# A change to a kernel

A Trainium2 kernel in raw Bass. Each change is traced through the code before it is run; then its result is given, and at the end why.

## The inputs

From the reference program:

~~~python
kernel_name = 'mk_seq_preln_d1_jaxref_r8_a8cc95'
~~~

The reference program's inputs, by name, type and shape:

~~~text
L0_attn_x: float32 [1, 2048, 256]
L0_attn_w_qkv: float32 [384, 256]
L0_attn_w_proj: float32 [256, 256]
L0_attn_q_gain: float32 [16]
L0_ffn_w_router: float32 [256, 8]
L0_ffn_w1: float32 [8, 256, 176]
L0_ffn_w2: float32 [8, 176, 256]
L0_ffn_w3: float32 [8, 256, 176]
L0_ffn_ws1: float32 [256, 352]
L0_ffn_ws2: float32 [352, 256]
L0_ffn_ws3: float32 [256, 352]
~~~

## The kernel

This version passes the check below. Parts that the changes do not touch are left out, as marked.

~~~python
from contextlib import ExitStack
import numpy as np
import concourse.bass as bass
from concourse import mybir
ALU = mybir.AluOpType
ACT = mybir.ActivationFunctionType
AX = mybir.AxisListType.X
F32 = mybir.dt.float32
F32R = mybir.dt.float32r
BF16 = mybir.dt.bfloat16
I32 = mybir.dt.int32
P = 128
T = 2048
D = 256
KD = D // P
NT = T // P
CH = 512
TPC = CH // P
NC = T // CH
NH, NKV, HD = 16, 4, 16
HPG = NH // NKV
# ... lines 22 to 28 stand in the diff
E, F, FS = 8, 176, 352
FH = F // 2
UP = 2 * F
SH = -(-FS // P)
FLAT = NC * SH
TILES = (2 * T - E) // P + E
NYO = 4
SPARE = TILES - 2 * T // P
ROWS = E * T + SPARE * P
PADS = 15
ID, WEIGHT = D, D + 1
ROW = D + 2
# ... lines 41 to 43 left out
SMALL_STEPS = 11
EXP_LOW, EXP_HIGH = -80.0, 70.0
NPB = 4
NSB = 3
LAG = 2
# ... lines 49 to 71 stand in the diff
    1: [("out", 1, 3)], 4: [("out", 0, 0)], 5: [("step", 0, 0)], 6: [("step", 1, 0)], 8: [("step", 2, 0)],
    9: [("step", 3, 0)], 12: [("out", 0, 1)], 14: [("step", 4, 0)], 15: [("step", 5, 0)], 16: [("step", 0, 1)],
# ... lines 74 to 80 left out
    (2, 0): [("step", 2, 3), ("step", 3, 3)], (4, 0): [("step", 4, 3), ("step", 5, 3)],
    (5, 0): [("step", 7, 2), ("step", 6, 3)], (6, 1): [("step", 7, 3)],
# ... lines 83 to 91 stand in the diff
FLAT_FIRST = (NC - 1) * SH
LOW_ON_DVE = range(4, FLAT)
def shared_rows(m):
    return P if m < SH - 1 else FS - (SH - 1) * P
def first_col(u):
    j, kt = UNITS[u]
    return max(0, kt - TPC * j) * P
def on_diagonal(u):
    j, kt = UNITS[u]
    return kt >= TPC * j
def build(nc, x, w_qkv, w_proj, q_gain, w_router, w1, w2, w3, ws1, ws2_in, ws3, rope_cos, rope_sin, out):
    x_t = x.rearrange("a (t p) d -> (a p) t d", p=P)
    out_t = out.rearrange("a (t p) d -> (a p) t d", p=P)
    with ExitStack() as ctx:
        def sb(name, shape, dt, where=ctx):
            return where.enter_context(nc.sbuf_tensor(name, shape, dt))
        def sem(name):
            return ctx.enter_context(nc.semaphore(name))
        ident = sb("ident", [P, P], F32)
# ... lines 111 to 124 left out
        sel_b = sb("sel_b", [P, TPC + 1, E], BF16)
# ... lines 126 to 136 left out
        sm = sb("sm", [P, 5, NT * HS], F32)
        x_aff = sb("x_aff", [P, 2, NT], F32)
        y_sb = sb("y_sb", [P, NT, D], F32)
        v_sb = sb("v_sb", [P, NT, VW], F32)
# ... lines 141 to 144 left out
        qk = sb("qk", [P, 2, PAIRS + 1, T], F32R, attn)
# ... lines 146 to 175 left out
        sb("hold_parity", [P, (PAIRS + 1) * T], F32)
        prep = ExitStack()
        qkv = sb("qkv", [P, NT, QKV], F32, prep)
# ... lines 179 to 187 stand in the diff
        parts = sb("parts", [P, NSPLIT, 2, PIECE_COLS], F32R, split)
        split.close()
        part1 = sb("part1", [P, QKV * D // P], BF16, prep)
        part2 = sb("part2", [P, QKV * D // P + QKV * D // P // GROUP], BF16, prep)
        xT_hi = sb("xT_hi", [P, 2, KD, CH], F32R, prep)
        xT_lo = sb("xT_lo", [P, 2, KD, CH], F32R, prep)
        tern = sb("tern", [P, 2, 3, D], BF16, prep)
        wload = sb("wload", [P, 2, 3, D], F32, prep)
        wb_proj = sb("wb_proj", [P, 2 * D], BF16, prep)
        cos_sb = sb("cos_sb", [P, NT, HD], F32, prep)
        sin_sb = sb("sin_sb", [P, NT, HD], F32, prep)
# ... lines 199 to 205 stand in the diff
        prep.close()
        x2T = sb("x2T", [P, NC, 2, KD, CH], F32R)
# ... lines 208 to 212 left out
        ws2 = sb("ws2", [P, 2, SH, D], F32R)
# ... lines 214 to 217 left out
        ps = ctx.enter_context(nc.psum_tensor("ps", [P, 8, CH], F32))
        O_BANK, X_BANK = 6, 7
# ... lines 220 to 223 left out
        ld_raw = [sem(f"ld_raw{i}") for i in range(NRAW)]
# ... lines 225 to 227 left out
        ld_ws = sem("ld_ws")
# ... lines 229 to 232 left out
        consts = sem("consts")
        small_done = sem("small_done")
# ... lines 235 to 240 left out
        ternT = sem("ternT")
        wT_ready = sem("wT_ready")
        aff_ready = sem("aff_ready")
        xn_ready = sem("xn_ready")
        xT_psum = sem("xT_psum")
        xT_hi_ready = sem("xT_hi_ready")
# ... lines 247 to 253 stand in the diff
        s_ready = sem("s_ready")
        exp_done = sem("exp_done")
# ... lines 256 to 266 left out
        zeroed = sem("zeroed")
        copied_pool = sem("copied_pool")
        copied_act = sem("copied_act")
        padded = sem("padded")
# ... lines 271 to 298 left out
        rows_d = nc.dram_tensor("rows_by_expert", (ROWS, ROW), F32, kind="Internal").ap()
        w13_d = nc.dram_tensor("w13_parts", (P, 2, KD, E, UP), F32, kind="Internal").ap()
        ws_d = nc.dram_tensor("ws_parts", (P, 2, KD, 2, FS), F32, kind="Internal").ap()
# ... lines 302 to 307 stand in the diff
            after_attention = use - X_LAST - len(ORDER) + uses(AFTER)
            return O_BANK if after_attention > 1 and after_attention % 2 == 0 else X_BANK
        def line(ap):
            return ap.rearrange("p t h d -> p (t h d)")
# ... lines 312 to 316 left out
        def pieces_of(n):
            kind, *at = PIECES[n]
            if kind == "shared":
                k, = at
                rows = slice(k * P, (k + 1) * P)
# ... lines 322 to 326 left out
            if kind == "up":
                w, k, half = at
# ... lines 329 to 349 left out
        def _(sp):
# ... lines 351 to 354 left out
            sp.dma_start(gain[:], q_gain.partition_broadcast(P)).then_inc(ld_small, 16)
            sp.dma_start(wr_f[:], w_router.rearrange("(k p) e -> p k e", p=P)).then_inc(ld_small, 16)
# ... lines 357 to 371 stand in the diff
                for r, at, shape, src, _ in pieces_of(n):
                    sp.dma_start(shaped(raw[0:r, n % NRAW, at:at + size_of(shape)], shape), src
                                 ).then_inc(ld_raw[n % NRAW], 16)
            def store_parts(n):
                sp.wait_ge(split_done, n + 1)
                for r, at, shape, _, to in pieces_of(n):
# ... lines 378 to 396 stand in the diff
            sp.dma_start(ws2[0:last_rows].bitcast(F32)[:, :, SH - 1], ws2_d[0:last_rows, :, SH - 1]).then_inc(ld_ws, 16)
            sp.wait_ge(x_free, step_use(3, 0))
            sp.dma_start(res[:], x_t[:, TPC:2 * TPC, :]).then_inc(ld_res, 16)
            for part in range(2):
                sp.dma_start(w13[:, part].bitcast(F32), w13_d[:, part]).then_inc(ld_w13, 16)
            for j in range(2, NC):
                sp.wait_ge(x_free, step_use(3, j - 1))
                sp.dma_start(res[:], x_t[:, j * TPC:(j + 1) * TPC, :]).then_inc(ld_res, 16)
            sp.wait_ge(pv_done, NPB + NU * NKV)
# ... lines 406 to 409 left out
            for i in range(TILES):
                row = nc.sync.value_load(tile_r[0:1, i:i + 1], min_val=0, max_val=ROWS - P)
# ... lines 412 to 414 left out
                sp.dma_start(xg[:, i % NXG, :], rows_d[bass.ds(row, P), :]).then_inc(ld_xg[i % NXG], 16)
# ... lines 416 to 426 left out
        def _(pool):
            nc.gpsimd.memset(ident[:], 0.0).then_inc(consts, 1)
# ... lines 429 to 440 stand in the diff
                                        pattern=[[-1, P]], channel_multiplier=1).then_inc(consts, 1)
            for t, keep in ((below, ALU.is_gt), (upto, ALU.is_ge)):
                nc.gpsimd.affine_select(out=t[:], in_=t[:], compare_op=keep, fill=0.0, base=0,
# ... lines 444 to 450 stand in the diff
                pool.wait_ge(consts, numbered + 2)
                nc.gpsimd.tensor_copy(to, ints[:, 0:n]).then_inc(consts, 1)
                pool.wait_ge(consts, numbered + 3)
                numbered += 2
            assert numbered == CONSTS - 2
            nc.gpsimd.tensor_copy(reach[:], bases[:]).then_inc(consts, 1)
            pool.wait_ge(ld_small, 64)
            steps = {"n": 0}
            def small(ins):
                steps["n"] += 1
                ins.then_inc(small_done, 1)
                pool.wait_ge(small_done, steps["n"])
            G = nc.gpsimd
            bound, minus, over = small_w[:, 0, :], small_w[:, 1, :], small_w[:, 2, :]
            small(G.tensor_scalar(bound, gain[:], float(HD), 0.0, ALU.mult, ALU.max))
            small(G.tensor_scalar(minus, gain[:], -float(HD), 0.0, ALU.mult, ALU.max))
            small(G.tensor_tensor(bound, bound, minus, ALU.add))
            small(G.tensor_scalar(over, bound, -2.0, (EXP_HIGH - EXP_LOW) / SCALE, ALU.mult, ALU.add))
# ... lines 469 to 479 stand in the diff
                    ins = nc.gpsimd.tensor_scalar(x_sb[:, t, :], x_sb[:, t, :], x_aff[:, 0, t:t + 1],
                                                  x_aff[:, 1, t:t + 1], ALU.mult, ALU.add)
                ins.then_inc(xn_ready, 1)
            def mask(g, u):
                pool.wait_ge(exp_done, NSB + 2 * NU * g + 2 * (u + 1))
                pool.sem_inc(pool_passed, 1)
                c0 = first_col(u)
                t = prob[:, u % NPB, :, c0:c0 + P]
                nc.gpsimd.affine_select(out=t, in_=t, compare_op=ALU.is_ge, fill=0.0, base=0,
                                        pattern=[[0, HPG], [1, P]], channel_multiplier=-1).then_inc(mask_done, 1)
            def split_piece(n):
                pool.wait_ge(ld_raw[n % NRAW], raw_loaded(n))
                if n >= NSPLIT:
                    pool.wait_ge(st_parts[n % NSPLIT], parts_stored(n - NSPLIT))
                for r, at, shape, _, _ in pieces_of(n):
                    a, hi, lo = (t[0:r, at:at + size_of(shape)] for t in (
                        raw[:, n % NRAW], parts[:, n % NSPLIT, 0], parts[:, n % NSPLIT, 1]))
                    nc.gpsimd.tensor_copy(hi, a).then_inc(split_step, 1)
# ... lines 498 to 522 left out
            def send_rows(j, part):
                if part == 0:
                    pool.wait_ge(padded, 16 * (ROWS // (PADS * P)))
# ... lines 526 to 552 left out
            def hidden_low(n):
# ... lines 554 to 557 left out
                nc.gpsimd.tensor_tensor(hid_lo[0:r, n % 2, :], hid[0:r, n % 2, :], hid_hi[0:r, n % 2, :].bitcast(F32),
                                        ALU.subtract).then_inc(hid_lo_pool, 1)
# ... lines 560 to 571 left out
        def _(act):
# ... lines 573 to 578 left out
            def high_part_x(c):
                act.wait_ge(xT_psum, c + 1)
# ... lines 581 to 583 left out
            def take_qkv(c):
                for t in range(TPC * c, TPC * (c + 1)):
                    act.wait_ge(qkv_psum, t + 1)
                    nc.scalar.copy(qkv[:, t, :], ps[:, 4 + t % 3, 0:QKV]).then_inc(qkv_ready, 1)
            def magnitude_and_sign(n, size):
                wb, mag, sign = weight_parts(n, size)
# ... lines 590 to 595 stand in the diff
            act.wait_ge(ternT, 1)
            nc.scalar.copy(wqT[:].rearrange("p k c -> p (k c)"), xb[:, 0:KD * QKV]).then_inc(wT_ready, 1)
            take_qkv(0)
            high_part_x(1)
# ... lines 600 to 605 stand in the diff
                c0 = first_col(u)
                for hf in range(2):
                    n = 2 * u + hf
                    act.wait_ge(s_ready, 2 * NU * g + n + 1)
                    if hf == 0:
                        act.wait_ge(pv_done, NU * g + u + 1)
                    b = 2 * (n % NSB)
                    nc.scalar.activation(prob[:, u % NPB, 2 * hf:2 * hf + 2, c0:CH], ps[:, b:b + 2, c0:CH],
                                         ACT.Exp, scale=SCALE).then_inc(exp_done, 1)
# ... lines 615 to 628 left out
                nc.scalar.activation(sc[:, 1], sc[:, 0], ACT.Exp, scale=-1.0).then_inc(score_ready, 1)
            def steps(events):
# ... lines 631 to 637 stand in the diff
                exps(NKV - 1, u)
                steps(LAST_GROUP.get(u - 2, ()))
# ... lines 640 to 655 left out
            act.wait_ge(pv_done, NPB + NU * NKV)
# ... lines 657 to 698 left out
        def _(dve):
            chain = {"n": 0, "base": 0}
            def link(ins):
                chain["n"] += 1
                ins.then_inc(vseq, 1)
                dve.wait_ge(vseq, chain["base"] + chain["n"])
# ... lines 705 to 721 left out
            def round_weights(n, rows):
                dve.wait_ge(ld_w[n], 16)
                wb, _, _ = weight_parts(n, rows * D)
                V.tensor_copy(wb, wload[:, n, 0:rows, :].rearrange("p r d -> p (r d)")).then_inc(wb_ready, 1)
            def group_scales(n, rows):
                gr, size = rows * D // GROUP, rows * D
# ... lines 728 to 735 left out
                link(V.tensor_single_scalar(low, scale_b, 257.0 / 512.0, ALU.mult))
            def ternary(n, rows):
# ... lines 738 to 744 stand in the diff
                    c = slice(g * GROUP, (g + 1) * GROUP)
                    ins = V.scalar_tensor_tensor(val[:, c], mag[:, c], low[:, g:g + 1], sign[:, c], ALU.is_gt, ALU.mult)
# ... lines 747 to 752 left out
                V.tensor_tensor(wt, wb, diff, ALU.add).then_inc(tern_ready, 1)
# ... lines 754 to 759 left out
            def affine_x(c0, c1):
                t0, t1 = TPC * c0, TPC * c1
# ... lines 762 to 776 left out
            group_scales(0, QKV // P)
            ternary(0, QKV // P)
            low_part_x(0)
# ... lines 780 to 841 stand in the diff
                              ).then_inc(v_ready, 1)
            def copy_output(g, j):
                dve.wait_ge(pv_done, NPB + NU * g + LAST_OF[j] + 1)
                V.tensor_copy(o_sb[:], ps[:, O_BANK, :]).then_inc(o_copied, 1)
            def take_output(g, j):
                next_use()
                o = ps[:, X_BANK, :].rearrange("p (t h d) -> p t h d", t=TPC, h=HPG)
                link(V.reciprocal(rec[:], o[:, :, :, HD]))
                for t in range(TPC):
                    ins = V.tensor_tensor(
                        y_sb[:, TPC * j + t, bass.ds(g * HPG * HD, HPG * HD)].rearrange("p (h d) -> p h d", d=HD),
                        o[:, t, :, 0:HD], rec[:, t, :].unsqueeze(2).broadcast_to([P, HPG, HD]), ALU.mult)
                ins.then_inc(x_free, 1)
            def output(g, j):
                copy_output(g, j)
# ... lines 857 to 903 stand in the diff
                take_output(g - 1, NC - 1)
                output(g, 0)
# ... lines 906 to 917 stand in the diff
            def rows_of(j):
                return y_sb[:, j * TPC:(j + 1) * TPC, :]
            RMS, LN = slice(TPC, 2 * TPC), slice(0, TPC)
            def row_stats(j, where):
                if where is RMS:
                    dve.wait_ge(x_free, X_LAST + ORDER.index(("out", 0, j)) + 1)
# ... lines 924 to 937 left out
            def low_part(n, j):
                bank = next_bank()
                if n < 2:
                    dve.wait_ge(yT_hi_ready, 2 * j + n + 1)
                    hi, lo = yT_hi[:, n, :], yT_lo[:, n, :]
                else:
                    dve.wait_ge(x2T_hi_ready, 2 * j + n - 3)
                    hi, lo = x2T_hi[j][:, n - 4, :], x2T_lo[j][:, n - 4, :]
                V.tensor_tensor(lo, ps[:, bank, :], hi.bitcast(F32), ALU.subtract).then_inc(x_free, 1)
            def add_residual(n, j):
# ... lines 948 to 950 left out
                t0 = 2 * (n - 2)
# ... lines 952 to 954 left out
                if n == 3:
                    link(ins)
                    dve.sem_inc(x_free, 1)
                else:
                    ins.then_inc(x_free, 1)
# ... lines 960 to 967 left out
            def logits(j):
# ... lines 969 to 971 left out
                dve.sem_inc(x_free, 1)
                dve.sem_inc(logit_ready, 1)
            def choose(j):
# ... lines 975 to 986 left out
                V.tensor_single_scalar(sel_b[:, 0:TPC, :], rank, 1.5, ALU.is_lt).then_inc(sel_ready, 1)
# ... lines 988 to 995 left out
            def place(j):
                bank = next_bank()
                got = ps[:, bank, 0:(TPC + 1) * E].rearrange("p (t e) -> p t e", e=E)
                at = sc[:, 3]
# ... lines 1000 to 1006 left out
                dve.sem_inc(x_free, 1)
            def list_tiles():
# ... lines 1009 to 1019 left out
                past = wide[:, 0:TILES * E].rearrange("p (i e) -> p i e", e=E)
# ... lines 1021 to 1037 left out
            def hidden_low(n):
# ... lines 1039 to 1041 left out
                V.tensor_tensor(hid_lo[0:r, n % 2, :], hid[0:r, n % 2, :], hid_hi[0:r, n % 2, :].bitcast(F32),
                                ALU.subtract).then_inc(hid_lo_dve, 1)
# ... lines 1044 to 1134 left out
            def tile_hidden(i):
                dve.wait_ge(sil2_ready, i + 1)
                V.scalar_tensor_tensor(hid2[:, i % 2, :], sil2[:, i % 2, :], xg[:, i % NXG, WEIGHT:WEIGHT + 1],
                                       ps[:, i % 2, F:UP], ALU.mult, ALU.mult).then_inc(hid2_ready, 1)
# ... lines 1139 to 1143 left out
            def tile_out(i):
# ... lines 1145 to 1147 left out
                V.tensor_tensor(yo[:, i % NYO, :], ps[:, 4 + i % 2, 0:D], yl[:, i % 2, :], ALU.add).then_inc(yo_ready, 1)
# ... lines 1149 to 1177 left out
        def _(pe):
            M = nc.tensor.matmul
            pe.sem_inc(exp_done, NSB)
            pe.sem_inc(pv_done, NPB)
            pe.sem_inc(o_copied, 1)
            pe.wait_ge(consts, CONSTS)
            def turn_ternary(n, rows):
                pe.wait_ge(tern_ready, n + 1)
                for k in range(KD):
                    for r in range(rows):
                        o = (k * rows + r) * P
                        ins = nc.tensor.transpose(xb[:, o:o + P], tern[:, n, r, k * P:(k + 1) * P], ident_b[:])
                return ins
            def turn_x(c):
                pe.wait_ge(xn_ready, c + 1)
                if c >= 2:
                    pe.wait_ge(xT_lo_ready, c - 1)
                for k in range(KD):
                    for t in range(TPC):
                        ins = nc.tensor.transpose(ps[:, 2 * (c % 2) + k, t * P:(t + 1) * P],
                                                  x_sb[:, TPC * c + t, k * P:(k + 1) * P], ident[:])
                ins.then_inc(xT_psum, 1)
            def project(c):
                pe.wait_ge(xT_hi_ready, c + 1)
                pe.wait_ge(xT_lo_ready, c + 1)
                if c == 0:
                    pe.wait_ge(wT_ready, 1)
                for t in range(TPC * c, TPC * (c + 1)):
                    if t >= 3:
                        pe.wait_ge(qkv_ready, t - 2)
                    n = 0
                    for part in (xT_hi, xT_lo):
                        for k in range(KD):
                            o = (t % TPC) * P
                            ins = M(ps[:, 4 + t % 3, 0:QKV], part[:, c % 2, k, o:o + P], wqT[:, k, :],
# ... lines 1213 to 1244 stand in the diff
                for hf in range(2):
# ... lines 1246 to 1253 stand in the diff
                    ins.then_inc(s_ready, 1)
            diagonal = [u for u in range(NU) if on_diagonal(u)]
            def times_values(g, u):
                j, kt = UNITS[u]
# ... lines 1258 to 1262 left out
                if on_diagonal(u):
                    pe.wait_ge(mask_done, len(diagonal) * g + diagonal.index(u) + 1)
                else:
                    pe.wait_ge(exp_done, NSB + 2 * NU * g + 2 * (u + 1))
# ... lines 1267 to 1281 left out
            def step(n, j):
# ... lines 1283 to 1286 left out
                pe.wait_ge(x_free, use - (2 if use > X_LAST + len(ORDER) - uses(AFTER) + 1 else 1))
                if n in (0, 1):
                    if n == 0:
                        pe.wait_ge(x_free, X_LAST + ORDER.index(("out", 0, j)) + 1)
                    turn_half(bank, y_sb[:, TPC * j:TPC * (j + 1), :], n)
                elif n in (2, 3):
                    if n == 2:
                        pe.wait_ge(x_free, step_use(1, j))
# ... lines 1295 to 1306 left out
                elif n == 6:
                    pe.wait_ge(x_free, step_use(5, j))
# ... lines 1309 to 1327 left out
            def exchange(g, schedule, q, parts_next):
                for kind, *args in schedule.get(q, ()):
                    if kind == "out":
# ... lines 1331 to 1340 stand in the diff
                        turn_ternary(1, D // P).then_inc(x_full, 1)
                    else:
                        step(*args)
            def attend(g, schedule, following, parts_next=None):
# ... lines 1345 to 1362 stand in the diff
            assert xuse["n"] == X_MID
            for g in range(1, NKV - 1):
                xuse["base"], xuse["n"] = X_MID + (g - 1) * uses(MID_GROUP), 0
                attend(g, MID_GROUP, True, NC + 1 + g)
# ... lines 1367 to 1370 left out
            def up(n):
                j, m = divmod(n, SH)
                r = shared_rows(m)
                if m == 0:
                    pe.wait_ge(x2T_hi_ready, 2 * j + 2)
                    pe.wait_ge(x_free, step_use(5, j))
# ... lines 1377 to 1379 left out
                for w, done, free in ((0, h1_ready, sil_ready), (1, h3_ready, hid_ready)):
# ... lines 1381 to 1388 left out
                    ins.then_inc(done, 1)
# ... lines 1390 to 1414 left out
            pe.wait_ge(exp_done, NSB + 2 * NU * NKV)
# ... lines 1416 to 1491 left out
def kernel(**inputs):
# ... lines 1493 to 1495 left out
    arrays, args = {}, {}
    def give(name, a):
        a = np.ascontiguousarray(a)
        arrays[f"in_{name}"] = a
        args[name] = nc.dram_tensor(f"in_{name}", a.shape, mybir.dt.from_np(a.dtype), kind="ExternalInput").ap()
    for name, key in _INS.items():
        give(name, inputs[key])
    cos, sin = rope_tables()
    give("rope_cos", cos)
    give("rope_sin", sin)
    args["out"] = nc.dram_tensor("out", (1, T, D), F32, kind="ExternalOutput").ap()
# ... lines 1507 to 1510 left out
~~~

## The check

Each version is built for the chip and then run in the instruction-level simulator with its race detector on. The run must end, and the outputs must be finite and agree with the reference within bounds. A version can fail by a data race, a semaphore race, a deadlock, NaN or inf, wrong values, a read of memory that it has not written, or a refusal by the build. The simulator fills memory that was never written with NaN and refuses most reads of bytes that still belong to an earlier tile.

## Change 1, to the kernel above

~~~diff
--- before.py
+++ after.py
@@ -22,7 +22,6 @@
 QKV = (NH + 2 * NKV) * HD
 HS = HPG + 1
 SLOT = 64
-KR = 3 * HD + 2
 PAIRS = HPG // 2
 VW = 32
 GROUP = 128
@@ -49,23 +48,23 @@
 UNITS = [(j, kt) for j in range(NC) for kt in range(TPC * (j + 1))]
 NU = len(UNITS)
 LAST_OF = [max(u for u, (c, _) in enumerate(UNITS) if c == j) for j in range(NC)]
-RPC = 3
-ROUNDS = RPC * NC
+ROUNDS = NC
+QKD = (HS + 1) * HD
+HI, LO = 0, 1
+Q_PARTS, K_PARTS = (HI, LO, HI), (HI, HI, LO)
+MOVES = 2 * len(Q_PARTS) + len(K_PARTS)
+K_BY_ACT = 2
 PIECES = [("shared", k) for k in range(KD)] + [("shared down",)]
 PIECES += [("up", w, k, half) for w in range(2) for k in range(KD) for half in range(2)]
 PIECES += [("down", h, pair) for h in range(2) for pair in range(E // 2)]
 PIECE_COLS = 3 * D
 NRAW, NSPLIT = 3, 2
-CONSTS = 25
+CONSTS = 24
 NXG = 8
-NEXT_ROUNDS = {26 + r: [("round", 1, r)] for r in range(ROUNDS - 2)}
-NEXT_ROUNDS[NU - 1] = [("round", 1, r) for r in (ROUNDS - 2, ROUNDS - 1)]
+NEXT_ROUNDS = {26 + 2 * r: [("round", 1, r)] for r in range(ROUNDS)}
 FIRST_GROUP = {
-    0: [("round", 0, 3)], 1: [("round", 0, 4), ("round", 0, 5)], 4: [("out", 0, 0)],
-    8: [("round", 0, 6), ("round", 0, 7)], 9: [("round", 0, 8)], 12: [("out", 0, 1)],
-    15: [("round", 0, 9)], 16: [("round", 0, 10)], 17: [("round", 0, 11)], 24: [("out", 0, 2)],
-    **{31 + r: [("round", 1, r)] for r in range(ROUNDS - 4)},
-    NU - 1: [("weights",)] + [("round", 1, r) for r in range(ROUNDS - 4, ROUNDS)],
+    0: [("round", 0, 1)], 4: [("out", 0, 0)], 8: [("round", 0, 2)], 12: [("out", 0, 1)], 16: [("round", 0, 3)],
+    24: [("out", 0, 2)], **{30 + 2 * r: [("round", 1, r)] for r in range(ROUNDS)}, NU - 1: [("weights",)],
 }
 MID_GROUP = {1: [("out", 1, 3)], 4: [("out", 0, 0)], 12: [("out", 0, 1)], 24: [("out", 0, 2)], **NEXT_ROUNDS}
 LAST_GROUP = {
@@ -83,9 +82,17 @@
 }
 def uses(schedule):
     return sum(len(v) for v in schedule.values())
-X_FIRST = RPC
+X_FIRST = 1
 X_MID = X_FIRST + uses(FIRST_GROUP)
 X_LAST = X_MID + (NKV - 2) * uses(MID_GROUP)
+def round_use(g, c):
+    if g == 0 and c == 0:
+        return 1
+    schedule, base = (FIRST_GROUP, X_FIRST) if g < 2 else (MID_GROUP, X_MID + (g - 2) * uses(MID_GROUP))
+    before = [v for u in sorted(schedule) for v in schedule[u]]
+    return base + before.index(("round", min(g, 1), c)) + 1
+def moved(g, c):
+    return 16 * (MOVES + (2 if c == 0 else 0)) * (g + 1) - (16 * len(K_PARTS) if c < K_BY_ACT else 0)
 ORDER = [v for u in sorted(LAST_GROUP) for v in LAST_GROUP[u]] + [v for u in sorted(AFTER) for v in AFTER[u]]
 EXP_AT = {19: 0, 31: 1}
 SPLIT_AT = {3: 1, 11: 3, 23: 6}
@@ -179,9 +186,9 @@
         over = ExitStack()
         x_sb = sb("x_sb", [P, NT, D], F32, over)
         over.close()
-        stack = sb("stack", [P, NT, 2 * (PAIRS + 1), SLOT], F32, prep)
+        qT = sb("qT", [P, 2, T], F32R, prep)
         wk_a = sb("wk_a", [P, NT, HS, HD], F32, prep)
-        wk_b = sb("wk_b", [P, NT, HS, HD], F32, prep)
+        wk_b = sb("wk_b", [P, NT, HS + 1, HD], F32, prep)
         wk_c = sb("wk_c", [P, NT, HS, HD], F32, prep)
         split = ExitStack()
         raw = sb("raw", [P, NRAW, PIECE_COLS], F32, split)
@@ -199,7 +206,8 @@
         gain = sb("gain", [P, NH], F32, prep)
         shift = sb("shift", [P, NH], F32, prep)
         small_w = sb("small_w", [P, 3, NH], F32, prep)
-        shift_parts = sb("shift_parts", [P, NH, 2], F32, prep)
+        shift_rows = sb("shift_rows", [P, NH, HD], F32, prep)
+        shT = sb("shT", [P, 2, P], F32R, prep)
         wqT = sb("wqT", [P, KD, QKV], F32R, prep)
         pads = sb("pads", [P, 1, ROW], F32, prep)
         pad_ids = sb("pad_ids", [P, ROWS // P, 1], I32, prep)
@@ -247,7 +255,13 @@
         xT_lo_ready = sem("xT_lo_ready")
         qkv_psum = sem("qkv_psum")
         qkv_ready = sem("qkv_ready")
-        stack_ready = sem("stack_ready")
+        rot_ready = sem("rot_ready")
+        shift_psum = sem("shift_psum")
+        shift_ready = sem("shift_ready")
+        ones_ready = sem("ones_ready")
+        hi_taken = sem("hi_taken")
+        ld_qk = [sem(f"ld_qk{c}") for c in range(NC)]
+        ld_first_k = [sem(f"ld_first_k{c}") for c in range(K_BY_ACT)]
         x_full = sem("x_full")
         x_free = sem("x_free")
         v_ready = sem("v_ready")
@@ -302,6 +316,18 @@
         ws2_d = nc.dram_tensor("ws2_parts", (P, 2, SH, D), F32, kind="Internal").ap()
         w2_d = nc.dram_tensor("w2_parts_d", (FH, 2, E, 2, D), F32, kind="Internal").ap()
         pair_d = nc.dram_tensor("pair_out", (2 * T + ROWS, D), F32, kind="Internal").ap()
+        qk_f, qT_f, shT_f = (t[:].bitcast(F32) for t in (qk, qT, shT))
+        def move_q(queue, g, c, hf, want, done):
+            cs = slice(c * CH, (c + 1) * CH)
+            for n, part in enumerate(Q_PARTS):
+                if part == want:
+                    queue.dma_start(qk_f[n:P:4, (g + 1) % 2, hf, cs],
+                                    qT_f[2 * HD * hf:2 * HD * (hf + 1), part, cs]).then_inc(done, 16)
+        def move_k(queue, g, c, want, done):
+            cs = slice(c * CH, (c + 1) * CH)
+            for n, part in enumerate(K_PARTS):
+                if part == want:
+                    queue.dma_start(qk_f[n:P:4, (g + 1) % 2, PAIRS, cs], qT_f[HPG * HD:QKD, part, cs]).then_inc(done, 16)
         def step_use(n, j):
             return X_LAST + ORDER.index(("step", n, j)) + 1
         def bank_of(use):
@@ -357,15 +383,27 @@
             sp.dma_start(cos_sb[:], rope_cos.rearrange("(t p) d -> p t d", p=P)).then_inc(ld_small, 16)
             sp.dma_start(sin_sb[:], rope_sin.rearrange("(t p) d -> p t d", p=P)).then_inc(ld_small, 16)
             sp.dma_start(wload[:, 1, 0:2, :], w_proj.rearrange("(r p) d -> p r d", p=P)).then_inc(ld_w[1], 16)
-            sp.wait_ge(consts, CONSTS)
-            for b in range(ROWS // (PADS * P)):
-                sp.dma_start(rows_d[b * PADS * P:(b + 1) * PADS * P, :].rearrange("(k p) c -> p k c", p=P),
-                             pads[:].broadcast_to([P, PADS, ROW])).then_inc(zeroed, 16)
-            sp.wait_ge(zeroed, 16 * (ROWS // (PADS * P)))
-            for b in range(ROWS // (PADS * P)):
-                sp.dma_start(rows_d[b * PADS * P:(b + 1) * PADS * P, ID:ID + 1].rearrange("(k p) c -> p k c", p=P),
-                             pad_ids[:, b * PADS:(b + 1) * PADS, :].bitcast(F32),
-                             allow_slow_non_contiguous=True).then_inc(padded, 16)
+            def move_shifts(g):
+                for hf in range(2):
+                    half, row = divmod((2 * g + hf) * 2 * HD, P)
+                    sp.dma_start(qk_f[3:P:4, (g + 1) % 2, hf, :].rearrange("p (a c) -> p a c", c=P),
+                                 shT_f[row:row + 2 * HD, half, :].unsqueeze(1).broadcast_to([2 * HD, T // P, P])
+                                 ).then_inc(ld_qk[0], 16)
+            def move(g, c):
+                if g == 0 and c == 0:
+                    move_shifts(g)
+                for want, ready, at in ((HI, hi_taken, NC * g + c + 1), (LO, x_free, round_use(g, c))):
+                    sp.wait_ge(ready, at)
+                    for hf in range(2):
+                        move_q(sp, g, c, hf, want, ld_qk[c])
+                    if g > 0 or c >= K_BY_ACT:
+                        move_k(sp, g, c, want, ld_qk[c])
+                if g > 0 and c == 0:
+                    move_shifts(g)
+            def clear_rows(b0, b1):
+                for b in range(b0, b1):
+                    sp.dma_start(rows_d[b * PADS * P:(b + 1) * PADS * P, :].rearrange("(k p) c -> p k c", p=P),
+                                 pads[:].broadcast_to([P, PADS, ROW])).then_inc(zeroed, 16)
             def load_raw(n):
                 if n >= NRAW:
                     sp.wait_ge(split_done, n - NRAW + 1)
@@ -378,19 +416,53 @@
                     for part in range(2):
                         sp.dma_start(to[part], shaped(parts_f[0:r, n % NSPLIT, part, at:at + size_of(shape)], shape)
                                      ).then_inc(st_parts[n % NSPLIT], 16)
+            def next_piece(n):
+                if n + NRAW - 1 < len(PIECES):
+                    load_raw(n + NRAW - 1)
+                store_parts(n)
+            def number_pads(b):
+                sp.dma_start(rows_d[b * PADS * P:(b + 1) * PADS * P, ID:ID + 1].rearrange("(k p) c -> p k c", p=P),
+                             pad_ids[:, b * PADS:(b + 1) * PADS, :].bitcast(F32),
+                             allow_slow_non_contiguous=True).then_inc(padded, 16)
             parts_f = parts[:].bitcast(F32)
+            blocks = ROWS // (PADS * P)
+            assert len(PIECES) == 10 + blocks
+            sp.wait_ge(ones_ready, 2)
+            sp.wait_ge(shift_ready, 1)
+            for c in range(NC):
+                move(0, c)
+            sp.wait_ge(consts, CONSTS)
+            clear_rows(0, 4)
+            for c in range(NC):
+                move(1, c)
+            clear_rows(4, 7)
             sp.wait_ge(s_ready, 2 * NU + 2 * (LAG + 1))
             for n in range(NRAW - 1):
                 load_raw(n)
-            for n in range(len(PIECES)):
-                if n + NRAW - 1 < len(PIECES):
-                    load_raw(n + NRAW - 1)
-                store_parts(n)
+            clear_rows(7, blocks)
+            for n in range(4):
+                next_piece(n)
+            for c in range(NC):
+                move(2, c)
+                if c < NC - 1:
+                    next_piece(4 + 2 * c)
+                    next_piece(5 + 2 * c)
+            sp.wait_ge(zeroed, 16 * blocks)
+            for n in range(10, 14):
+                next_piece(n)
+                number_pads(n - 10)
+            for c in range(NC):
+                move(3, c)
+                for n in range(14 + 2 * c, min(16 + 2 * c, len(PIECES))):
+                    next_piece(n)
+                    number_pads(n - 10)
             for b in range(NSPLIT):
                 sp.wait_ge(st_parts[b], parts_stored(len(range(b, len(PIECES), NSPLIT)) * NSPLIT - NSPLIT + b))
             sp.wait_ge(s_ready, 2 * NU * (NKV - 1))
             sp.dma_start(res[:], x_t[:, 0:TPC, :]).then_inc(ld_res, 16)
             sp.wait_ge(x_free, X_LAST)
+            for c in range(NC):
+                sp.wait_ge(ld_qk[c], moved(NKV - 1, c))
             sp.dma_start(ws[:].bitcast(F32), ws_d).then_inc(ld_ws, 16)
             sp.dma_start(ws2[:].bitcast(F32)[:, :, 0:SH - 1], ws2_d[:, :, 0:SH - 1]).then_inc(ld_ws, 16)
             last_rows = shared_rows(SH - 1)
@@ -429,12 +501,9 @@
             nc.gpsimd.memset(ident_b[:], 0.0).then_inc(consts, 1)
             for t in (below, upto, before_b, ones_b):
                 nc.gpsimd.memset(t[:], 1.0).then_inc(consts, 1)
-            for t in (v_sb, sel_b, pads):
+            for t in (v_sb, sel_b, pads, shift_rows):
                 nc.gpsimd.memset(t[:], 0.0).then_inc(consts, 1)
-            past = NT * D // (2 * (PAIRS + 1) * SLOT)
-            nc.gpsimd.memset(stack[:, past, HPG:, KR:SLOT], 0.0).then_inc(consts, 1)
-            nc.gpsimd.memset(stack[:, past + 1:, :, KR:SLOT], 0.0).then_inc(consts, 1)
-            pool.wait_ge(consts, 11)
+            pool.wait_ge(consts, 10)
             nc.gpsimd.memset(v_sb[:, :, HD:HD + 1], 1.0).then_inc(consts, 1)
             for t in (ident, ident_b):
                 nc.gpsimd.affine_select(out=t[:], in_=t[:], compare_op=ALU.not_equal, fill=1.0, base=0,
@@ -444,7 +513,7 @@
                                         pattern=[[1, E], [-1, E]], channel_multiplier=0).then_inc(consts, 1)
             nc.gpsimd.affine_select(out=before_b[:], in_=before_b[:], compare_op=ALU.is_gt, fill=0.0, base=0,
                                     pattern=[[1, P]], channel_multiplier=-1).then_inc(consts, 1)
-            numbered = 17
+            numbered = 16
             nc.gpsimd.iota(pad_ids[:, :, 0], pattern=[[P, ROWS // P]], base=2 * T, channel_multiplier=1).then_inc(consts, 1)
             for to, n, step in ((levels[:], NT, P), (numbers[:], TILES, 1), (bases[:], E, T)):
                 nc.gpsimd.iota(ints[:, 0:n], pattern=[[step, n]], base=0, channel_multiplier=0).then_inc(consts, 1)
@@ -469,11 +538,13 @@
             small(G.tensor_scalar(over, over, 0.0, -1.0, ALU.max, ALU.mult))
             small(G.tensor_scalar(over, over, EXP_HIGH / SCALE, 0.0, ALU.add, ALU.max))
             small(G.tensor_tensor(shift[:], over, bound, ALU.subtract))
-            small(G.tensor_copy(shift_parts[:, :, 0].bitcast(F32R), shift[:]))
-            small(G.tensor_tensor(shift_parts[:, :, 1], shift[:], shift_parts[:, :, 0], ALU.subtract))
+            small(G.tensor_copy(shift_rows[:, :, 0].bitcast(F32R), shift[:]))
+            small(G.tensor_tensor(shift_rows[:, :, 1], shift[:], shift_rows[:, :, 0], ALU.subtract))
             small(G.tensor_copy(wr[:, :, 0, :], wr_f[:]))
             small(G.tensor_tensor(wr[:, :, 1, :], wr_f[:], wr[:, :, 0, :].bitcast(F32), ALU.subtract))
             assert steps["n"] == SMALL_STEPS
+            for par in range(2):
+                nc.gpsimd.memset(qk[:, par, PAIRS, :].bitcast(F32), 1.0).then_inc(ones_ready, 1)
             pool.wait_ge(aff_ready, NC)
             for c in range(1, NC):
                 for t in range(TPC * c, TPC * (c + 1)):
@@ -590,6 +661,11 @@
                 act.wait_ge(wb_ready, n + 1)
                 nc.scalar.activation(mag, wb, ACT.Abs).then_inc(sign_ready, 1)
                 nc.scalar.activation(sign, wb, ACT.Sign).then_inc(sign_ready, 1)
+            def first_keys(c):
+                act.wait_ge(hi_taken, c + 1)
+                move_k(nc.scalar, 0, c, HI, ld_first_k[c])
+                act.wait_ge(x_free, round_use(0, c))
+                move_k(nc.scalar, 0, c, LO, ld_first_k[c])
             magnitude_and_sign(0, QKV * D // P)
             normalise()
             high_part_x(0)
@@ -600,6 +676,9 @@
             for c in range(1, NC):
                 if c + 1 < NC:
                     high_part_x(c + 1)
+                if c == 1:
+                    act.wait_ge(ones_ready, 2)
+                    first_keys(0)
                 take_qkv(c)
             magnitude_and_sign(1, D * D // P)
             def exps(g, u):
@@ -631,7 +710,11 @@
                 for kind, *args in events:
                     if kind == "step" and args[0] in (0, 1, 4, 5):
                         high_part(*args)
-            with act.Fori(0, NKV - 1) as g:
+            for u in range(NU):
+                if u == TPC:
+                    first_keys(1)
+                exps(0, u)
+            with act.Fori(1, NKV - 1) as g:
                 for u in range(NU):
                     exps(g, u)
             for u in range(NU):
@@ -738,7 +821,7 @@
                 gr, size = rows * D // GROUP, rows * D
                 wb, mag, sign = weight_parts(n, size)
                 wt = tern[:, n, 0:rows, :].rearrange("p r d -> p (r d)")
-                val, diff = line(wk_b[:])[:, 0:size], part2[:, 0:size]
+                val, diff = line(wk_c[:])[:, 0:size], part2[:, 0:size]
                 low, scale_f = sm[:, 2, 0:gr], sm[:, 1, 0:gr]
                 dve.wait_ge(sign_ready, 2 * n + 2)
                 for g in range(gr):
@@ -780,62 +863,57 @@
             statistics_x(1, NC)
             affine_x(1, NC)
             half = HD // 2
-            def norm_qk(g, t0, t1):
+            def columns_qk(g, t0, t1):
+                q = qkv[:, t0:t1, bass.ds(g * HPG * HD, HPG * HD)].rearrange("p t (h d) -> p t h d", d=HD)
+                return q, qkv[:, t0:t1, bass.ds(g * HD + NH * HD, HD)]
+            def squares_qk(g, t0, t1):
                 nt = t1 - t0
-                q = qkv[:, t0:t1, bass.ds(g * HPG * HD, HPG * HD)].rearrange("p t (h d) -> p t h d", d=HD)
-                k = qkv[:, t0:t1, bass.ds(g * HD + NH * HD, HD)]
-                a, b = wk_a[:, t0:t1], wk_b[:, t0:t1]
+                q, k = columns_qk(g, t0, t1)
+                a = wk_a[:, t0:t1]
                 V.tensor_tensor(a[:, :, 0:HPG, :], q, q, ALU.mult)
                 link(V.tensor_tensor(a[:, :, HPG, :], k, k, ALU.mult))
-                n = nt * HS
-                link(V.tensor_reduce(sm[:, 4, 0:n], a.rearrange("p t h d -> p (t h) d"), AX, ALU.add))
+                link(V.tensor_reduce(sm[:, 4, 0:nt * HS], a.rearrange("p t h d -> p (t h) d"), AX, ALU.add))
+            def scale_qk(g, t0, t1):
+                nt, n = t1 - t0, (t1 - t0) * HS
+                q, k = columns_qk(g, t0, t1)
+                b = wk_b[:, t0:t1]
                 rs = rsqrt(n, sm[:, 4, 0:n], 1.0 / HD, RMS_EPS).rearrange("p (t h) -> p t h", h=HS)
                 gq = gain[:, bass.ds(g * HPG, HPG)].unsqueeze(1).broadcast_to([P, nt, HPG])
                 link(V.tensor_tensor(rs[:, :, 0:HPG], rs[:, :, 0:HPG], gq, ALU.mult))
                 V.tensor_tensor(b[:, :, 0:HPG, :], q, rs[:, :, 0:HPG].unsqueeze(3).broadcast_to([P, nt, HPG, HD]),
                                 ALU.mult)
                 link(V.tensor_tensor(b[:, :, HPG, :], k, rs[:, :, HPG:HS].broadcast_to([P, nt, HD]), ALU.mult))
+            def norm_qk(g, t0, t1):
+                squares_qk(g, t0, t1)
+                scale_qk(g, t0, t1)
             def rotate(t0, t1):
                 nt = t1 - t0
                 a, b, c = wk_a[:, t0:t1], wk_b[:, t0:t1], wk_c[:, t0:t1]
-                flat = lambda ap: ap.rearrange("p t h d -> p (t h d)")
+                flat = lambda ap: ap.rearrange("p t h d -> p t (h d)")
                 cos = cos_sb[:, t0:t1].unsqueeze(2).broadcast_to([P, nt, HS, HD])
-                V.tensor_tensor(a, b, cos, ALU.mult)
+                V.tensor_tensor(a, b[:, :, 0:HS], cos, ALU.mult)
                 for to, frm in ((0, half), (half, 0)):
                     sin = sin_sb[:, t0:t1, to:to + half].unsqueeze(2).broadcast_to([P, nt, HS, half])
-                    ins = V.tensor_tensor(c[:, :, :, to:to + half], b[:, :, :, frm:frm + half], sin, ALU.mult)
+                    ins = V.tensor_tensor(c[:, :, :, to:to + half], b[:, :, 0:HS, frm:frm + half], sin, ALU.mult)
                 link(ins)
-                link(V.tensor_tensor(flat(b), flat(a), flat(c), ALU.add))
-            def split(g, t0, t1):
-                nt = t1 - t0
-                q, k = wk_b[:, t0:t1, 0:HPG, :], wk_b[:, t0:t1, HPG, :]
-                to = stack[:, t0:t1]
-                if isinstance(g, int) and g == 0:
-                    dve.wait_ge(xT_psum, 2 if t0 == 0 else NC)
-                    V.memset(to[:, :, HPG:, KR - 2:KR], 1.0)
-                V.tensor_copy(to[:, :, 0:HPG, 0:HD].bitcast(F32R), q)
-                for d in range(2):
-                    ins = V.tensor_copy(
-                        to[:, :, HPG + d, 0:2 * HD].bitcast(F32R).rearrange("p t (a c) -> p t a c", c=HD),
-                        k.unsqueeze(2).broadcast_to([P, nt, 2, HD]))
-                link(ins)
-                V.tensor_copy(to[:, :, 0:HPG, 2 * HD:3 * HD], to[:, :, 0:HPG, 0:HD])
-                V.tensor_tensor(to[:, :, 0:HPG, HD:2 * HD], q, to[:, :, 0:HPG, 0:HD], ALU.subtract)
-                for d in range(2):
-                    V.tensor_tensor(to[:, :, HPG + d, 2 * HD:3 * HD], k, to[:, :, HPG + d, 0:HD], ALU.subtract)
-                s = shift_parts[:, bass.ds(g * HPG, HPG), :].unsqueeze(1).broadcast_to([P, nt, HPG, 2])
-                V.tensor_copy(to[:, :, 0:HPG, KR - 2:KR], s).then_inc(stack_ready, 1)
+                V.tensor_tensor(flat(b[:, :, 0:HPG]), flat(a[:, :, 0:HPG]), flat(c[:, :, 0:HPG]), ALU.add)
+                twice = lambda ap: ap[:, :, HPG, :].unsqueeze(2).broadcast_to([P, nt, 2, HD])
+                link(V.tensor_tensor(b[:, :, HPG:, :], twice(a), twice(c), ALU.add))
+                dve.sem_inc(rot_ready, 1)
             xuse = {"base": 0, "n": 0}
             def next_use():
                 xuse["n"] += 1
                 dve.wait_ge(x_full, xuse["base"] + xuse["n"])
-            def take_rounds(par, r0, r1):
-                for r in range(r0, r1):
-                    next_use()
-                    c, i = r // RPC, r % RPC
-                    to = slice(c * CH, (c + 1) * CH)
-                    V.tensor_copy(qk[:, bass.ds(par, 1), i, to].rearrange("p a c -> p (a c)"),
-                                  ps[:, X_BANK, :]).then_inc(x_free, 1)
+            def take_round(g, c):
+                next_use()
+                if not (isinstance(g, int) and g == 0):
+                    dve.wait_ge(ld_qk[c], moved(g - 1, c))
+                    if c < K_BY_ACT:
+                        dve.wait_ge(ld_first_k[c], 16 * len(K_PARTS))
+                hi, lo = (qT[0:QKD, part, c * CH:(c + 1) * CH] for part in range(2))
+                link(V.tensor_copy(hi, ps[0:QKD, X_BANK, :]))
+                dve.sem_inc(hi_taken, 1)
+                V.tensor_tensor(lo, ps[0:QKD, X_BANK, :], hi.bitcast(F32), ALU.subtract).then_inc(x_free, 1)
             def values(g):
                 dve.wait_ge(pv_done, NPB + NU * g)
                 V.tensor_copy(v_sb[:, :, 0:HD], qkv[:, :, bass.ds(g * HD + (NH + NKV) * HD, HD)]
@@ -857,47 +935,46 @@
                 take_output(g, j)
             dve.wait_ge(consts, CONSTS)
             dve.wait_ge(ld_small, 64)
+            dve.wait_ge(shift_psum, 1)
+            V.tensor_copy(shT[:], ps[:, X_BANK, 0:2 * P].rearrange("p (a c) -> p a c", c=P)).then_inc(shift_ready, 1)
             dve.wait_ge(qkv_ready, TPC)
             norm_qk(0, 0, TPC)
+            rotate(0, TPC)
             low_part_x(1)
+            take_round(0, 0)
             low_part_x(2)
             round_weights(1, D // P)
-            rotate(0, TPC)
-            dve.wait_ge(small_done, SMALL_STEPS)
-            split(0, 0, TPC)
+            dve.wait_ge(qkv_ready, 2 * TPC)
+            squares_qk(0, TPC, 2 * TPC)
             low_part_x(3)
-            dve.wait_ge(qkv_ready, 2 * TPC)
-            norm_qk(0, TPC, 2 * TPC)
-            take_rounds(1, 0, RPC)
+            scale_qk(0, TPC, 2 * TPC)
             dve.wait_ge(qkv_ready, NT)
             values(0)
+            rotate(TPC, 2 * TPC)
+            squares_qk(0, 2 * TPC, NT)
             for c in range(1, NC):
+                take_round(0, c)
                 if c == 1:
-                    rotate(TPC * c, TPC * (c + 1))
-                split(0, TPC * c, TPC * (c + 1))
-                take_rounds(1, RPC * c, RPC * (c + 1))
-                if c == 1:
-                    norm_qk(0, 2 * TPC, 3 * TPC)
-                    output(0, 0)
+                    copy_output(0, 0)
+                    scale_qk(0, 2 * TPC, NT)
+                    take_output(0, 0)
                 if c == 2:
-                    norm_qk(0, 3 * TPC, NT)
                     output(0, 1)
                 if c < NC - 1:
                     rotate(TPC * (c + 1), TPC * (c + 2))
             norm_qk(1, 0, NT)
             output(0, NC - 2)
             rotate(0, NT)
-            split(1, 0, NT)
             group_scales(1, D // P)
             ternary(1, D // P)
-            take_rounds(0, 0, ROUNDS - 4)
+            for c in range(NC):
+                take_round(1, c)
             copy_output(0, NC - 1)
             values(1)
             next_use()
             V.tensor_copy(wpT[:].rearrange("p k c -> p (k c)"), xb[:, 0:KD * D]).then_inc(x_free, 1)
-            take_rounds(0, ROUNDS - 4, ROUNDS)
             assert xuse["n"] == X_MID, xuse
-            PER_GROUP = 23
+            PER_GROUP = 26
             with dve.Fori(1, NKV - 1) as g:
                 looped(g - 1, PER_GROUP)
                 xuse["base"], xuse["n"] = X_MID + (g - 1) * uses(MID_GROUP), 0
@@ -906,12 +983,11 @@
                 norm_qk(g + 1, 0, NT)
                 output(g, 1)
                 rotate(0, NT)
-                split(g + 1, 0, NT)
                 output(g, 2)
-                take_rounds(g % 2, 0, ROUNDS - 2)
+                for c in range(NC):
+                    take_round(g + 1, c)
                 copy_output(g, NC - 1)
                 values(g + 1)
-                take_rounds(g % 2, ROUNDS - 2, ROUNDS)
                 assert xuse["n"] == uses(MID_GROUP)
                 loop_ends(NKV - 2, PER_GROUP)
             xuse["base"], xuse["n"] = X_LAST, 0
@@ -1213,32 +1289,38 @@
                                     start=(n == 0), stop=(n == 2 * KD - 1))
                             n += 1
                     ins.then_inc(qkv_psum, 1)
-            turn_x(0)
-            turn_ternary(0, QKV // P).then_inc(ternT, 1)
-            project(0)
-            turn_x(1)
-            for c in range(1, NC):
-                if c + 1 < NC:
-                    turn_x(c + 1)
-                project(c)
-            pe.wait_ge(qkv_ready, NT)
             xuse = {"base": 0, "n": 0}
             def next_use():
                 pe.wait_ge(x_free, xuse["base"] + xuse["n"])
                 xuse["n"] += 1
-            def turn_round(r, parts):
-                pe.wait_ge(stack_ready, parts)
-                if not (isinstance(xuse["base"], int) and xuse["base"] + xuse["n"] == 0):
+            def turn_round(c, parts):
+                pe.wait_ge(rot_ready, parts)
+                if isinstance(xuse["base"], int) and xuse["base"] + xuse["n"] == 0:
+                    pe.wait_ge(shift_ready, 1)
+                    xuse["n"] += 1
+                else:
                     next_use()
-                else:
-                    xuse["n"] += 1
-                    pe.wait_ge(wT_ready, 1)
-                c, i = r // RPC, r % RPC
                 for t in range(TPC):
-                    ins = nc.tensor.transpose(ps[:, X_BANK, t * P:(t + 1) * P],
-                                              stack[:, TPC * c + t, 2 * i:2 * i + 2, :].rearrange("p s c -> p (s c)"),
-                                              ident[:])
+                    ins = nc.tensor.transpose(ps[0:QKD, X_BANK, t * P:(t + 1) * P],
+                                              wk_b[:, TPC * c + t, :, :].rearrange("p h d -> p (h d)"), ident[:])
                 ins.then_inc(x_full, 1)
+            turn_x(0)
+            turn_ternary(0, QKV // P).then_inc(ternT, 1)
+            project(0)
+            pe.wait_ge(small_done, SMALL_STEPS)
+            for half in range(2):
+                ins = nc.tensor.transpose(ps[:, X_BANK, half * P:(half + 1) * P],
+                                          shift_rows[:].rearrange("p h d -> p (h d)")[:, half * P:(half + 1) * P],
+                                          ident[:])
+            ins.then_inc(shift_psum, 1)
+            turn_x(1)
+            turn_x(2)
+            turn_round(0, 1)
+            project(1)
+            turn_x(3)
+            project(2)
+            project(3)
+            pe.wait_ge(qkv_ready, NT)
             def scores(g, u, par):
                 j, kt = UNITS[u]
                 c0 = first_col(u)
@@ -1246,8 +1328,12 @@
                     n = 2 * u + hf
                     prev = n - NSB if n >= NSB else [q - 2 * NU for q in range(2 * NU) if q % NSB == n][-1]
                     pe.wait_ge(exp_done, NSB + 2 * NU * g + prev + 1)
+                    if hf == 0 and kt == 0:
+                        pe.wait_ge(ld_qk[j], moved(g, j))
+                        if g == 0 and j < K_BY_ACT:
+                            pe.wait_ge(ld_first_k[j], 16 * len(K_PARTS))
                     for h in range(2):
-                        rows = slice(SLOT * h, SLOT * h + KR)
+                        rows = slice(SLOT * h, SLOT * (h + 1))
                         ins = M(ps[:, 2 * (n % NSB) + h, c0:CH], qk[rows, par, PAIRS, kt * P:(kt + 1) * P],
                                 qk[rows, par, hf, j * CH + c0:(j + 1) * CH], start=True, stop=True,
                                 tile_position=(SLOT * h, 0))
@@ -1331,10 +1417,8 @@
                         turn_output(g - args[0], args[1])
                     elif kind == "round" and args[0] == 1:
                         turn_round(args[1], parts_next)
-                        if args[1] == RPC - 1:
-                            xuse["first chunk"] = xuse["n"]
                     elif kind == "round":
-                        turn_round(args[1], 1 + args[1] // RPC)
+                        turn_round(args[1], 1 + args[1])
                     elif kind == "weights":
                         pe.wait_ge(tern_ready, 2)
                         next_use()
@@ -1345,18 +1429,11 @@
                 for q in range(NU):
                     u = q + LAG
                     if u < NU:
-                        if isinstance(g, int) and g == 0 and UNITS[u][1] == 0 and UNITS[u][0] > 0:
-                            pe.wait_ge(x_free, xuse["base"] + xuse["n"])
                         scores(g, u, (g + 1) % 2)
                     elif following:
-                        if u == NU:
-                            pe.wait_ge(x_free, xuse["base"] + xuse["first chunk"])
                         scores(g + 1, u - NU, g % 2)
                     times_values(g, q)
                     exchange(g, schedule, q, parts_next)
-            for r in range(RPC):
-                turn_round(r, 1)
-            pe.wait_ge(x_free, RPC)
             for u in range(LAG):
                 scores(0, u, 1)
             attend(0, FIRST_GROUP, True, NC + 1)
~~~

### Trace

1. Hunks in diff order.
- Constants: `KR` and `RPC` go; `ROUNDS`=4, `QKD`=96, `MOVES`=9, `CONSTS`=24; schedules shrink; `round_use` and `moved` are new.
- Tensors: `stack` becomes `qT`, `wk_b` gains a sixth slot, `shift_rows` and `shT` are new.
- Semaphores: `rot_ready`, `shift_psum`, `shift_ready`, `ones_ready`, `hi_taken`, `ld_qk`, `ld_first_k`.
- SP: `qk` is now filled by DMA; pieces, row clears and pad numbers are interleaved with the moves.
- Pool: one memset more, two fewer; ones into `qk`.
- ACT: `first_keys`. DVE: `ternary` uses `wk_c`; norm is split; `take_round`. PE: shift transposes, 96-column rounds, 64-row scores.

2. Does the new row layout compute the same product? `qk_f[n:P:4, ...]` has 32 partitions, matching the 32 source rows `2*HD*hf:2*HD*(hf+1)`. Source row i lands at 4i+n, so head 0 fills rows 0-63 and head 1 fills 64-127. The n pairs are hi·hi, lo·hi, hi·lo. Row 4i+3 holds shift against ones. In `shift_rows`, d=0 is hi, d=1 is lo and the rest is zero, so the shift is added once. `divmod((2g+hf)*32,128)` gives (0,0),(0,32),(0,64),(0,96),(1,0)..., matching the columns h*16+d of the two transposes. K rows come from 64:96, where `twice` put two copies. The stepped partition is dim 0 of the DMA pattern, as the Trainium skill's DMA page wants it.

3. Are all bytes of `qk` written? Columns of n=0..2 arrive chunk by chunk, and n=3 for all T with chunk 0. K row 3 comes from Pool's memset. SP waits `ones_ready` 2 first and ACT does too, so the memset cannot land on top of keys. Rows 96-127 of `qT` are never read.

4. Counts on `ld_qk`. g=0,c=0: two shifts plus six q moves are 8·16=128; `moved(0,0)`=176-48=128. g=1,c=0: 128+11·16=304; `moved`=352-48=304. c=1: 96, then 240. c=2: nine moves, 144. ACT's three key moves give 48. Every wait is for a full total. Can a later group's increments fill an earlier wait? Chunk c of g+1 needs `hi_taken`, hence PE's turn at q≥26 (or 30), after `scores` of unit 24 has waited; DVE waits for the previous group before it overwrites. No mixing.

5. `consts`: 2+4+4=10, then v_sb, two identities, two masks and `before_b` make 16; `numbered` ends at 22, plus the pad iota and `reach`, which is 24. The assert holds.

6. X bank uses. FIRST_GROUP has 11 entries, so `X_MID`=12. DVE takes: round 0; round 1, out 0; round 2, out 1; round 3, out 2; four rounds; weights. That is 12, in PE's order. Round (0,1) is use 2, as `round_use` says. `rot_ready`: 1,2,3,4 for the chunks and 5 for group 1, equal to `NC + 1`. `PER_GROUP`: `split` loses one link and four rounds add four, 23-1+4=26.

7. `x_sb` alias. `x_sb` is 16·256·4=16384 bytes and `qT` is 2·2048·4=16384, so `qT` covers it exactly and `wk_a` stays clear. The first take writes bytes 0-2047 and 8192-10239, which are t=0,1,8,9. t=8,9 are chunk 2. PE issues `turn_x(2)` before `turn_round(0, 1)`, and the skill's TensorE page has matmuls completing in order. DVE waits `x_full`. Chunk c=2 hits t=12,13; `turn_x(3)` precedes that round. Closed.

8. Startup cycle? PE needs `small_done`, which Pool reaches without PE. DVE's `shift_psum` wait follows `low_part_x(0)` and the affine. PE `turn_x(2)` needs `xT_lo_ready` 1. ACT does `high_part_x(2)`, then `first_keys(0)`, which needs `take_round(0,0)`; that needs only `turn_round(0,1)` and `low_part_x(1)`. PE `project(1)` fills t=4..6 while ACT is busy; t=7 needs `qkv_ready` 5, after `first_keys`. DVE's wait for `2 * TPC` comes after `low_part_x(2)`, so `project(2)` can run. It drains. The shift transposes use bank 7, after `project(0)` has waited `wT_ready`; the next turn waits `shift_ready`.

9. `first_keys(1)` sits at u=4 of ACT. PE turns (0,1) at q=0 and needs unit 4 at q=2; ACT's exps 0-3 are already issued, and DVE reaches the take after `values(0)` and one rotation. No cycle.

10. SP and Pool in group 1. With `SPLIT_AT` read as 1, 3 and 6 pieces after units 3, 11 and 23, Pool wants 4..9 at unit 23, while SP stores 4 only after `move(2,0)`. Piece 6 therefore blocks Pool until PE's q=26. Does PE need a mask before then? Group 3's diagonal units are 36..39, so PE reaches q=26, 28 and 30 unmasked; SP stores 4,5 then 6,7, and Pool finishes 8,9. Group 2 behaves likewise with 14..18. The waits resolve before q=36.

11. Scratch lifetimes. `wk_b` must survive until the last transpose: `norm_qk(1, ...)` follows `take_round(0,3)`, whose `x_full` covers it. `ternary(1)` runs while `wk_b` awaits PE, and its `val` now lies in `wk_c`. `group_scales` and `weight_parts` are partly left out. `sm[:, 4]` between `squares_qk` and `scale_qk` sees only `take_round`, `low_part_x`, `values`, `rotate` and `copy_output`, none of which is shown writing it.

12. Same-engine hazards. The lo subtraction reads `hi` after `link`. `hi_taken` is raised after that wait. In `rotate` the last link is waited before `rot_ready`, and DVE order covers the unlinked add before it.

13. Parity reuse: `move(g,c)` overwrites what group g-2 read; the turn of g is issued in attend(g-1), after those matmuls. `move_shifts(g)` follows chunk 0's waits.

14. `if g == 0 and j < K_BY_ACT` lacks the `isinstance` guard used elsewhere. With a register g a raising comparison would stop the build, and the skill does not say whether it raises.

15. Late overlay. Prep shrinks by 8192 and grows by 1024+896+1024, a net 5248 bytes less, so late tensors meet other prep tensors. SP waits all `ld_qk` before `ws`, covering `qT` and `shT`; `pads` is covered by `zeroed`. `pad_ids` reads are not awaited on SP, and `res` loads before the `ld_qk` waits; their placement is left out. `x2T[:, 3]` would reach `qT` hi if it starts at `qkv`.

16. Forecast: no certain fault on the printed lines. The riskiest new access is the DMA reading `qT` against its rewrite, closed by `dve.wait_ge(ld_qk[c], moved(g - 1, c))` with the `ld_first_k` wait. What remains is a possible race in the unseen overlay and the unguarded comparison. A pass is expected.

Verdict before the run: it passes the check (chance of passing: 75 in 100).

### Result

The version passed the check. It also gave the right result on a Trainium2 chip.

## Why change 1 passed

A near version failed with a data race:

~~~text
RaceCondition: Single-core race (core 0)
WRITE(ws2) without proper synchronization with prior op READ(shT) that updates ld_qk0 to 640, but this WRITE only waited on ld_qk0 >= 480. Both are SDMA packets (numbered per (queue, engine) ring, over the whole run, in the order their producers registered them): prior is packets on HWDGE queue of SP (qSPDynamicHW) engines 0,1,2,3,4,5,6,7,8,9,10,11,12,13,14,15 (#196 on engine 0); current is packets on HWDGE queue of SP (qSPDynamicHW) engines 0,1,2,3,4,5,6,7,8,9,10,11,12,13,14,15 (#245 on engine 0): the two DMAs spray these bytes over their engines differently (or the simulator does not know wh [cut]
[cut]
~~~

From that version to this one:

~~~diff
--- before.py
+++ after.py
@@ -462,4 +462,6 @@
             sp.dma_start(res[:], x_t[:, 0:TPC, :]).then_inc(ld_res, 16)
             sp.wait_ge(x_free, X_LAST)
+            for c in range(NC):
+                sp.wait_ge(ld_qk[c], moved(NKV - 1, c))
             sp.dma_start(ws[:].bitcast(F32), ws_d).then_inc(ld_ws, 16)
             sp.dma_start(ws2[:].bitcast(F32)[:, :, 0:SH - 1], ws2_d[:, :, 0:SH - 1]).then_inc(ld_ws, 16)
~~~

The easiest place to break is the end of the moves, where SP reuses prep memory for late tensors. `move(3, c)` reads `qT`, and `move_shifts(3)` reads `shT`, by DMA. Both tensors belong to `prep`, which is closed before the late tensors are allocated.

`sp.wait_ge(x_free, X_LAST)` proves only that DVE took the last round. It says nothing about group 3's copies out of `qT` and `shT`. PE's wait for `moved(g, j)` at group 3 comes in units scored after that last round, so it does not order SP either.

The new loop `sp.wait_ge(ld_qk[c], moved(NKV - 1, c))` closes this. For c=0 it asks for 16·11·4-48 = 656.

The near version lacks only that loop. Its message gives READ(shT) ending at `ld_qk0` 640. That is 480 from groups 0 to 2, 144 from nine moves, and 16 from the first shift copy. The WRITE(ws2) was ordered only after 480, which equals `moved(2, 0)`, likely through DVE's `moved(g - 1, c)` wait in `take_round(3, 0)`. The rule comes from the message and from the Trainium skill's DMA page: DMAs on one queue that spray these bytes over their engines differently do not order each other, and the full completion count does.

The trace in hindsight. The forecast was right. Step 15 decided it with "SP waits all `ld_qk` before `ws`, covering `qT` and `shT`". It did not show why `x_free` alone is too weak; the near run does. Step 4's counts recount correctly.

One wording in step 10 is wrong: "Group 3's diagonal units are 36..39". Those are chunk 3's units in every group, and each group also has diagonals 0..3, 8..11 and 20..23. The conclusion that q=26 to 35 needs no mask stands. Step 11's list of calls between `squares_qk` and `scale_qk` is too long: only `low_part_x(3)` stands between the first pair, and `take_round(0, 1)` and `copy_output(0, 0)` between the second, while `values(0)` and the `rotate` call run between the two pairs. Its conclusion about `sm[:, 4]` is not changed by that.

Step 14's doubt about `g == 0` with a register does not arise: `scores` gets only Python ints as g. In the simulator the pass settles step 15's doubt about `pad_ids` and `res`, and step 10's stall. Steps 10, 11 and 15 rested partly on left-out lines or placement.

To carry over. When a change makes DMAs read scratch whose bytes are later reused, check that the reusing write is ordered after the completion of all of those DMAs, not only after the compute step that fed them.
